# A change to a kernel

A Trainium2 kernel in Tile for eight cores. Each change is traced through the code before it is run; then its result is given, and at the end why.

## The inputs

From the reference program:

~~~python
kernel_name = 'mk_recurrent_d2_jaxref_r4_5bc175'
~~~

The reference program's inputs, by name, type and shape, before any split over the cores:

~~~text
L0_attn_x: bfloat16 [4, 1024, 256]
L0_attn_Wz: bfloat16 [256, 256]
L0_attn_bz: bfloat16 [256]
L0_attn_Wh: bfloat16 [256, 256]
L0_attn_bh: bfloat16 [256]
L0_ffn_gate_weight: bfloat16 [16, 256]
L0_ffn_e_bias: bfloat16 [16]
L0_ffn_gate_proj: bfloat16 [16, 128, 256]
L0_ffn_up_proj: bfloat16 [16, 128, 256]
L0_ffn_down_proj: bfloat16 [16, 256, 128]
L1_attn_theta: bfloat16 [16, 16]
L1_attn_W_c: bfloat16 [256, 256]
L1_attn_b_c: bfloat16 [256]
L1_ffn_router_w: bfloat16 [16, 256]
L1_ffn_correction_bias: bfloat16 [16]
L1_ffn_gate_w: bfloat16 [16, 256, 64]
L1_ffn_up_w: bfloat16 [16, 256, 64]
L1_ffn_down_w: bfloat16 [16, 64, 256]
L1_ffn_shared_gate_w: bfloat16 [512, 256]
L1_ffn_shared_up_w: bfloat16 [512, 256]
L1_ffn_shared_down_w: bfloat16 [256, 512]
~~~

## The kernel

This version passes the check below. Lines that stand in the diff are not repeated here, as marked.

~~~python
import numpy as np
import concourse.bass as bass
from concourse import mybir
from concourse.libnrt import (
    PhysicalAddress,
    get_dma_mask_from_physical,
    logical_to_physical_core_id,
)
from concourse.masks import make_identity
BF = mybir.dt.bfloat16
F32 = mybir.dt.float32
I32 = mybir.dt.int32
ACT = mybir.ActivationFunctionType
OP = mybir.AluOpType
AX = mybir.AxisListType
ENG = mybir.EngineType
MESH = ("core_a", "core_b")
GROUPS = [list(range(8))]
BIG = 3.0e38
TWO_PI = 6.283185307179586
TINY = 1.0e-30
def input_shard_spec():
    return {"L0_attn_x": (MESH, "hbm", None)}
def route(arm, rank):
    node = arm.node_id_4
    lg = arm.logical - arm.logical % 8 + rank
    src = logical_to_physical_core_id(arm.logical % 128, node & 1, trn_type="TRN2")
    dst = logical_to_physical_core_id(lg % 128, node & 1, trn_type="TRN2")
    pa = PhysicalAddress.from_phys(dst, node_id=node)
    return pa, get_dma_mask_from_physical(src, dst)
def kernel(tc, ins, outs):
    nc = tc.nc
    out = outs[0]
    x_d = ins["L0_attn_x"]
    pid = nc.partition_id()
    V, A, G, P, S = nc.vector, nc.scalar, nc.gpsimd, nc.tensor, nc.sync
    masks = np.zeros((8, 9), np.float32)
# ... lines 38 to 44 stand in the diff
        tc.tile_pool(name="w", bufs=1) as wp,
        tc.tile_pool(name="act", bufs=1) as ap,
        tc.tile_pool(name="rot", bufs=3) as rp,
        tc.tile_pool(name="small", bufs=2) as sp,
        tc.tile_pool(name="ps", bufs=2, space=bass.MemoryType.PSUM) as pp,
        tc.manual_schedule(),
    ):
        xt = ap.tile([128, 4, 256], BF, name="xt")
        for hf in range(2):
            A.dma_start(
                out=xt[:, 2 * hf : 2 * hf + 2, :],
                in_=x_d[0, 256 * hf : 256 * hf + 256, :].rearrange("(t p) c -> p t c", p=128),
            )
        ident = wp.tile([128, 128], BF, name="ident")
        make_identity(nc, ident[:])
        nhalf = wp.tile([128, 2], F32, name="nhalf")
        G.memset(nhalf[:], -0.5)
# ... lines 62 to 68 stand in the diff
                G.dma_start(out=t[:], in_=ins[name][:].rearrange("(k p) -> p k", p=128))
            return t
        def row(name, n):
            t = wp.tile([128, n], BF, name=name + "_r")
            G.dma_start(out=t[:], in_=ins[name][:].unsqueeze(0).to_broadcast([128, n]))
            return t
        gwT = wp.tile([128, 2, 16], BF, name="gwT")
        wzT = wp.tile([128, 2, 256], BF, name="wzT")
        whT = wp.tile([128, 2, 256], BF, name="whT")
        gpT = wp.tile([128, 2, 2048], BF, name="gpT")
        upT = wp.tile([128, 2, 2048], BF, name="upT")
        dnT = wp.tile([128, 1, 4096], BF, name="dnT")
        gp_f = flat("L0_ffn_gate_proj", "e i h -> (e i) h")
        up_f = flat("L0_ffn_up_proj", "e i h -> (e i) h")
        dn_f = flat("L0_ffn_down_proj", "e h i -> (e h) i")
        T_ = S.dma_start_transpose
        T_(out=gwT[:], in_=ins["L0_ffn_gate_weight"][:])
        T_(out=wzT[:], in_=ins["L0_attn_Wz"][:])
        T_(out=whT[:], in_=ins["L0_attn_Wh"][:])
        def l0_weights(lo, hi, what):
            s, s2 = slice(lo, hi), slice(2 * lo, 2 * hi)
            if "g" in what:
                T_(out=gpT[:, :, s], in_=gp_f[s, :])
                T_(out=upT[:, :, s], in_=up_f[s, :])
            if "d" in what:
                T_(out=dnT[:, :, s2], in_=dn_f[s2, :])
        l0_weights(0, 512, "g")
# ... lines 96 to 109 stand in the diff
            rs = sp.tile([128, 2], F32, name="rs" + tag, tag="rs")
            G.tensor_tensor(out=rs[:], in0=ve[:], in1=nhalf[:], op=OP.pow)
            return mv, rs
        def ln_apply(src, mv, rs, tag, dve_tiles):
            nm = sp.tile([128, 2], F32, name="nmr" + tag, tag="nmr")
            V.scalar_tensor_tensor(out=nm[:], in0=mv[:, :, 0], scalar=-1.0, in1=rs[:], op0=OP.mult, op1=OP.mult)
            xn = sp.tile([128, 2, 256], BF, name="xn" + tag, tag="xn")
            for t in range(2):
                if t in dve_tiles:
                    V.tensor_scalar(
                        out=xn[:, t, :], in0=src[:, t, :], scalar1=mv[:, t, 0:1], scalar2=rs[:, t : t + 1],
                        op0=OP.subtract, op1=OP.mult,
                    )
                else:
                    A.activation(xn[:, t, :], src[:, t, :], ACT.Identity, bias=nm[:, t : t + 1], scale=rs[:, t : t + 1])
            return xn
        def ln_transpose(xn, dst, hf, tag, eng):
            pt = pp.tile([128, 2, 2, 128], BF, name="pt" + tag, tag="m")
            for t in range(2):
                for k in range(2):
                    P.transpose(out=pt[:, k, t, :], in_=xn[:, t, 128 * k : 128 * k + 128], identity=ident[:])
            (V.tensor_copy if eng == "v" else A.copy)(
                dst[:, :, 256 * hf : 256 * hf + 256], pt[:].rearrange("p k t c -> p k (t c)")
            )
        def router_logits(xnT, wT, t0, nt, layer):
            tg = "L%d%d" % (layer, t0)
            lg = pp.tile([128, nt, 16], F32, name="lg" + tg, tag="m")
            for t in range(nt):
                for k in range(2):
# ... lines 139 to 154 stand in the diff
            hi = T([128, 4 * nt, 2], "hi")
# ... lines 156 to 184 stand in the diff
            if layer == 1:
# ... lines 186 to 206 stand in the diff
            tg = "L%d%d" % (layer, t0)
            n = nt * 128
            ctp = pp.tile([16, nt, 128], BF, name="ctp" + tg, tag=tag)
            for t in range(nt):
# ... lines 211 to 246 stand in the diff
        bb = ap.tile([128, 2, 512], F32, name="bb")
        hh = ap.tile([128, 2, 512], F32, name="hh")
        pres = []
        for hk in range(2):
            cs = slice(128 * hk, 128 * hk + 128)
            kz = pp.tile([128, 512], F32, name="kz%d" % hk, tag="y")
            for k in range(2):
                P.matmul(kz[:], lhsT=wzT[:, k, cs], rhs=xnT[:, k, :], start=k == 0, stop=k == 1)
            pre = pp.tile([128, 512], F32, name="pre%d" % hk, tag="m")
            for k in range(2):
                P.matmul(pre[:], lhsT=wh2[:, k, cs], rhs=xnT[:, k, :], start=k == 0, stop=k == 1)
            A.activation(tt[:, hk, :], kz[:], ACT.Tanh, bias=hbz[:, hk : hk + 1], scale=0.5)
# ... lines 259 to 306 stand in the diff
        G.tensor_copy(cbf[:], cb_r[:].unsqueeze(1).to_broadcast([128, 2, 16]))
        x1 = ap.tile([128, 4, 256], F32, name="x1")
        xn1T = ap.tile([128, 2, 512], BF, name="xn1T")
        cb1 = [None, None]
        ys = {}
        hws = {}
        def gate_up(L, hf, j):
            hs = slice(256 * hf, 256 * hf + 256)
            gu = pp.tile([128, 2, 2, 256], F32, name="gu%d" % L, tag="gu")
            for d, ws in ((0, (gpT, gw1, sgT)), (1, (upT, uw1, suT))):
                for e in range(2):
                    for k in range(2):
                        if L == 0:
                            c0 = 128 * (2 * j + e)
                            lhsT = ws[0][:, k, c0 : c0 + 128]
                        elif j < 4:
                            e0 = 4 * j + 2 * e
                            lhsT = ws[1][:, k, e0 : e0 + 2, :].rearrange("p e h -> p (e h)")
                        else:
                            c0 = 256 * (j - 4) + 128 * e
                            lhsT = ws[2][:, k, c0 : c0 + 128]
                        P.matmul(
                            gu[:, d, e, :], lhsT=lhsT, rhs=(xnT if L == 0 else xn1T)[:, k, hs], start=k == 0, stop=k == 1
                        )
            sg = rp.tile([128, 2, 256], BF, name="sg", tag="sg")
            A.activation(sg[:], gu[:, 0], ACT.Silu)
            hw = rp.tile([128, 2, 256], BF, name="hw", tag="hw", bufs=12)
            V.tensor_tensor(out=hw[:], in0=sg[:], in1=gu[:, 1], op=OP.mult)
            hws[L, hf, j] = hw
        def combine(L, hf, j, eng):
            hw = hws[L, hf, j]
            cb = (cb0 if L == 0 else cb1)[hf]
            eng.tensor_tensor(out=hw[:], in0=hw[:], in1=cb[:, 2 * j : 2 * j + 2, :], op=OP.mult)
        def down(L, hf, j, first=False, last=False):
            if first:
                ys[L, hf] = pp.tile([128, 2, 256], F32, name="y%d_%d" % (L, hf), tag="y")
            y, hw = ys[L, hf], hws[L, hf, j]
            for e in range(2):
                if L == 0:
                    rhs = dnT[:, 0, 256 * (2 * j + e) : 256 * (2 * j + e) + 256]
                else:
                    rhs = dw1[:, 2 * j + e, :] if j < 4 else sdT[:, 2 * (j - 4) + e, :]
                for t in range(2):
                    P.matmul(
                        y[:, t, :], lhsT=hw[:, e, 128 * t : 128 * t + 128], rhs=rhs,
                        start=first and e == 0 and t == 0, stop=last and e == 1 and t == 1, skip_group_check=True,
                    )
        def cdown(L, hf, j, first=False, last=False, eng=None):
            combine(L, hf, j, eng or G)
            down(L, hf, j, first, last)
        def half_angle(src, shape, nm):
            ni = rp.tile(shape, I32, name="ni" + nm, tag="ni%d" % len(shape), bufs=2)
            V.tensor_scalar(out=ni[:], in0=src, scalar1=1.0 / TWO_PI, scalar2=None, op0=OP.mult)
            rr = rp.tile(shape, F32, name="rr" + nm, tag="rr%d" % len(shape), bufs=2)
            V.scalar_tensor_tensor(out=rr[:], in0=ni[:], scalar=-TWO_PI, in1=src, op0=OP.mult, op1=OP.add)
            return rr
        def sin_sq(rr):
            A.activation(rr[:], rr[:], ACT.Sin, scale=0.5)
            A.activation(rr[:], rr[:], ACT.Square)
        ctn = ap.tile([128, 2], F32, name="ctn")
        ctp_ = ap.tile([128, 2], F32, name="ctp_")
        pT = ap.tile([128, 2, 512], BF, name="pT")
        def cos_theta():
            rr = half_angle(th_b[:], [128, 2], "th")
            sin_sq(rr)
            V.tensor_scalar(out=ctp_[:], in0=rr[:], scalar1=-2.0, scalar2=1.0, op0=OP.mult, op1=OP.add)
            V.tensor_scalar(out=ctn[:], in0=ctp_[:], scalar1=-2.0, scalar2=None, op0=OP.mult)
        def project(rr, hf):
            sin_sq(rr)
            for k in range(2):
                A.activation(
                    pT[:, k, 256 * hf : 256 * hf + 256], rr[:, k, :], ACT.Identity,
                    scale=ctn[:, k : k + 1], bias=ctp_[:, k : k + 1],
                )
        hb = ap.tile([128, 2, 512], BF, name="hb")
        hts = [None, None]
        def h_tokens(hf):
            hT = pp.tile([128, 2, 256], BF, name="hT%d" % hf, tag="m")
            for t in range(2):
                for hk in range(2):
                    c0 = 256 * hf + 128 * t
                    P.transpose(out=hT[:, t, 128 * hk : 128 * hk + 128], in_=hb[:, hk, c0 : c0 + 128], identity=ident[:])
            hts[hf] = rp.tile([128, 2, 256], BF, name="hts", tag="hts", bufs=2)
# ... lines 390 to 417 stand in the diff
        A.copy(hrow[:], hrow_p[:].rearrange("o k c -> o (k c)"))
        with tc.collective(replica_groups=GROUPS, shared_outs=[hall[0:8, :]], sems=1) as cc:
# ... lines 420 to 490 stand in the diff
                pa, mask = route(arm, (arm.logical % 8) ^ 1)
                cc.remote_dma(
                    pO[:], pT[:], remote_sem=cc.sems[0], pid=pa.pnc, routing_id=pa.rid, dma_engine_mask=mask
                )
                cc.wait_inc(cc.sems[0], bin(mask).count("1"), acquire=[pO[:]])
        g1 = ap.tile([128, 4, 256], F32, name="g1")
# ... lines 497 to 505 stand in the diff
            vp = pp.tile([128, 2, 256], F32, name="vp", tag="m")
            for t in range(2):
                c0 = 256 * (kp % 2) + 128 * t
                for k in range(2):
# ... lines 510 to 533 stand in the diff
            qs = slice(128 * qt, 128 * qt + 128)
            ss = pp.tile([128, 2, 512], F32, name="ss", tag="gu")
            for i, src in enumerate((pT, pO)):
                for k in range(2):
                    P.matmul(ss[:, i, :], lhsT=pT[:, k, qs], rhs=src[:, k, :], start=k == 0, stop=k == 1)
            mx = sp.tile([128, 1], F32, name="mx", tag="mx")
            V.tensor_reduce(out=mx[:], in_=ss[:].rearrange("p a c -> p (a c)"), axis=AX.X, op=OP.max)
            nm = sp.tile([128, 1], F32, name="nm", tag="nm")
            V.tensor_scalar(out=nm[:], in0=mx[:], scalar1=-0.25, scalar2=None, op0=OP.mult)
            pe = rp.tile([128, 8, 128], BF, name="pe", tag="pe", bufs=2)
            sm = sp.tile([128, 1], F32, name="sm", tag="sm")
            A.activation(
                pe[:].rearrange("p a c -> p (a c)"), ss[:].rearrange("p a c -> p (a c)"), ACT.Exp,
# ... lines 547 to 553 stand in the diff
            pts = rp.tile([128, 8, 128], BF, name="pts", tag="pts", bufs=2)
# ... lines 555 to 560 stand in the diff
            o = pp.tile([128, 256], F32, name="o", tag="y")
            for kt in range(8):
                P.matmul(o[:], lhsT=pts[:, kt, :], rhs=vv[:, kt, :], start=kt == 0, stop=kt == 7)
            on = rp.tile([128, 256], F32, name="on", tag="on", bufs=2)
            V.scalar_tensor_tensor(out=on[:], in0=o[:], scalar=ri[:], in1=g1[:, qt, :], op0=OP.mult, op1=OP.mult)
# ... lines 566 to 576 stand in the diff
            for arm in tc.SwitchCoreId([ENG.Pool, ENG.SP], n=256):
                rank = arm.logical % 8
                if rank == 0:
                    cc.wait_entry_barrier(synchronizes=[xg[:]])
                    total = 0
                    base = arm.logical
                    for r in range(1, 8):
                        node = arm.node_id_4
                        src = logical_to_physical_core_id((base + r) % 128, node & 1, trn_type="TRN2")
                        dst = logical_to_physical_core_id(base % 128, node & 1, trn_type="TRN2")
                        total += bin(get_dma_mask_from_physical(src, dst)).count("1")
                    for qt in range(4):
                        cc.wait_inc(cc.sems[qt], total, acquire=[xg[:, :, qt, :]])
                        S.dma_start(out=of[:, 0, qt], in_=xo[:, qt, :])
                        S.dma_start(out=of[:, 1:8, qt], in_=xg[:, :, qt, :])
                else:
                    pa, mask = route(arm, 0)
                    for qt in range(4):
                        cc.remote_dma(
                            xg[:, rank - 1, qt, :], xo[:, qt, :], remote_sem=cc.sems[qt],
                            pid=pa.pnc, routing_id=pa.rid, dma_engine_mask=mask,
                        )
~~~

## The check

Each version is built for the chip and then run in the instruction-level simulator with its race detector on. The run must end, and the outputs must be finite and agree with the reference within bounds. A version can fail by a data race, a semaphore race, a deadlock, NaN or inf, wrong values, a read of memory that it has not written, or a refusal by the build. The simulator fills memory that was never written with NaN and refuses most reads of bytes that still belong to an earlier tile. Tile gives a tile its slot at its first write; tiles of one tag take their slots in the order in which the code first writes them, while other ready work may be reordered; a deadlock over slots is found when the kernel is built.

## Change 1, to the kernel above

~~~diff
--- before.py
+++ after.py
@@ -38,7 +38,7 @@
     for r in range(8):
         masks[r, r - 1 if r % 2 else 8] = 1.0
     mask_d = nc.inline_tensor(masks, name="carry_mask")
-    cT_d = nc.dram_tensor("combT_scratch", [3, 16, 512], BF, kind="Internal")
+    cT_d = nc.dram_tensor("combT_scratch", [2, 16, 256], BF, kind="Internal")
     def flat(name, pat):
         return ins[name][:].rearrange(pat)
     with (
@@ -62,7 +62,15 @@
         tiny = wp.tile([128, 1], F32, name="tiny")
         V.memset(tiny[:], TINY)
         warm = wp.tile([128, 1], F32, name="warm")
-        A.activation(warm[:], tiny[:], ACT.Silu)
+        A.activation(warm[:], tiny[:], ACT.Sigmoid)
+        hall = ap.tile([9, 256], F32, name="hall")
+        V.memset(hall[:], 2.0)
+        gs = wp.tile([128, 4, 8], F32, name="gs")
+        V.memset(gs[:], -BIG)
+        top2 = wp.tile([128, 4, 4, 8], F32, name="top2")
+        V.memset(top2[:], 2.0e38)
+        top4 = wp.tile([128, 4, 2, 8], F32, name="top4")
+        V.memset(top4[:], 2.0e38)
         def vec2(name):
             t = wp.tile([128, 2], BF, name=name + "_b")
             with nc.allow_non_contiguous_dma(reason="bias columns"):
@@ -96,14 +104,29 @@
         l0_weights(512, 1024, "g")
         l0_weights(1024, 2048, "g")
         l0_weights(0, 1024, "d")
+        l0_weights(1024, 2048, "d")
         eb_r = row("L0_ffn_e_bias", 16)
         bz_b = vec2("L0_attn_bz")
         bh_b = vec2("L0_attn_bh")
-        def ln_stats(src, tag):
+        mw = wp.tile([9, 1], F32, name="mw")
+        with nc.allow_non_contiguous_dma(reason="mask column"):
+            G.dma_start(out=mw[:], in_=mask_d[bass.ds(pid, 1), :].rearrange("o n -> n o"))
+        cb_r = row("L1_ffn_correction_bias", 16)
+        bc_r = row("L1_attn_b_c", 256)
+        th_b = wp.tile([128, 2], BF, name="th_b")
+        with nc.allow_non_contiguous_dma(reason="theta columns"):
+            G.dma_start(
+                out=th_b[:],
+                in_=ins["L1_attn_theta"][:].rearrange("h d -> (h d)").rearrange("(k p) -> p k", p=128),
+            )
+        def ln_stats(src, tag, mid=None):
             st = sp.tile([128, 2, 6], F32, name="st" + tag, tag="st")
             mv = sp.tile([128, 2, 2], F32, name="mv" + tag, tag="mv")
             for t in range(2):
                 V.bn_stats(out=st[:, t, :], in_=src[:, t, :])
+            if mid:
+                mid()
+            for t in range(2):
                 V.bn_aggr(out=mv[:, t, :], in_=st[:, t, :])
             ve = sp.tile([128, 2], F32, name="ve" + tag, tag="ve")
             V.tensor_scalar(out=ve[:], in0=mv[:, :, 1], scalar1=1e-5, scalar2=None, op0=OP.add)
@@ -139,16 +162,22 @@
                     c0 = 128 * (t0 + t)
                     P.matmul(lg[:, t, :], lhsT=xnT[:, k, c0 : c0 + 128], rhs=wT[:, k, :], start=k == 0, stop=k == 1)
             sl = sp.tile([128, nt, 16], F32, name="sl" + tg, tag="sl")
-            A.activation(sl[:], lg[:], ACT.Silu, bias=tiny[:])
+            if layer == 0:
+                A.activation(sl[:], lg[:], ACT.Sigmoid)
+            else:
+                A.activation(sl[:], lg[:], ACT.Silu, bias=tiny[:])
             return lg, sl
         def router_pick(lg, sl, bias, t0, nt, layer):
             tg = "L%d%d" % (layer, t0)
             def T(shape, nm):
                 return sp.tile(shape, F32, name=nm + tg, tag=nm)
-            sc = T([128, nt, 16], "sc")
-            V.tensor_scalar(out=sc[:], in0=lg[:], scalar1=TINY, scalar2=None, op0=OP.add)
-            V.reciprocal(out=sc[:], in_=sc[:])
-            V.tensor_tensor(out=sc[:], in0=sc[:], in1=sl[:], op=OP.mult)
+            if layer == 0:
+                sc = sl
+            else:
+                sc = T([128, nt, 16], "sc")
+                V.tensor_scalar(out=sc[:], in0=lg[:], scalar1=TINY, scalar2=None, op0=OP.add)
+                V.reciprocal(out=sc[:], in_=sc[:])
+                V.tensor_tensor(out=sc[:], in0=sc[:], in1=sl[:], op=OP.mult)
             sb = T([128, nt, 16], "sb")
             V.tensor_tensor(out=sb[:], in0=sc[:], in1=bias, op=OP.add)
             v = sb[:].rearrange("p t (g a b) -> p (t g) a b", g=4, a=2, b=2)
@@ -156,29 +185,22 @@
             lo = T([128, 4 * nt, 2], "lo")
             V.tensor_tensor(out=hi[:], in0=v[:, :, :, 0], in1=v[:, :, :, 1], op=OP.max)
             V.tensor_tensor(out=lo[:], in0=v[:, :, :, 0], in1=v[:, :, :, 1], op=OP.min)
-            t1 = T([128, 4 * nt], "t1")
-            t2 = T([128, 4 * nt], "t2")
-            t3 = T([128, 4 * nt], "t3")
-            V.tensor_tensor(out=t1[:], in0=hi[:, :, 0], in1=hi[:, :, 1], op=OP.max)
-            V.tensor_tensor(out=t2[:], in0=hi[:, :, 0], in1=hi[:, :, 1], op=OP.min)
-            V.tensor_tensor(out=t3[:], in0=lo[:, :, 0], in1=lo[:, :, 1], op=OP.max)
-            V.tensor_tensor(out=t2[:], in0=t2[:], in1=t3[:], op=OP.max)
-            gs = T([128, nt, 8], "gs")
-            V.memset(gs[:], -BIG)
-            V.tensor_tensor(
-                out=gs[:, :, 0:4], in0=t1[:].rearrange("p (t g) -> p t g", t=nt),
-                in1=t2[:].rearrange("p (t g) -> p t g", t=nt), op=OP.add,
-            )
-            top = T([128, nt, 8], "top")
+            c3 = T([128, 4 * nt, 3], "c3")
+            V.tensor_tensor(out=c3[:, :, 0], in0=hi[:, :, 0], in1=hi[:, :, 1], op=OP.add)
+            V.tensor_tensor(out=c3[:, :, 1:3], in0=hi[:], in1=lo[:], op=OP.add)
+            V.tensor_reduce(
+                out=gs[:, 0:nt, 0:4], in_=c3[:].rearrange("p (t g) c -> p t g c", t=nt), axis=AX.X, op=OP.max
+            )
             rep = T([128, nt, 8], "rep")
             gm = T([128, nt, 4], "gm")
             tmp = T([128, nt, 16], "tmp")
             for t in range(nt):
-                V.max(out=top[:, t, :], in_=gs[:, t, :])
-            V.memset(top[:, :, 2:8], 2.0 * 1.0e38)
+                V.max(out=top2[:, t, 0, :], in_=gs[:, t, :])
             for t in range(nt):
-                V.match_replace(out=rep[:, t, :], in_to_replace=top[:, t, :], in_values=gs[:, t, :], imm_value=-BIG)
-            V.tensor_tensor(out=gm[:], in0=rep[:, :, 0:4], in1=gs[:, :, 0:4], op=OP.is_lt)
+                V.match_replace(
+                    out=rep[:, t, :], in_to_replace=top2[:, t, :, 0:2], in_values=gs[:, t, :], imm_value=-BIG
+                )
+            V.tensor_tensor(out=gm[:], in0=rep[:, :, 0:4], in1=gs[:, 0:nt, 0:4], op=OP.is_lt)
             gmb = gm[:].unsqueeze(3).to_broadcast([128, nt, 4, 4])
             tv = tmp[:].rearrange("p t (g a) -> p t g a", g=4)
             V.tensor_tensor(out=tv, in0=sb[:].rearrange("p t (g a) -> p t g a", g=4), in1=gmb, op=OP.mult)
@@ -186,21 +208,24 @@
                 off = T([128, nt, 4], "off")
                 V.tensor_scalar(out=off[:], in0=gm[:], scalar1=-1.0, scalar2=1.0e37, op0=OP.add, op1=OP.mult)
                 V.tensor_tensor(out=tv, in0=tv, in1=off[:].unsqueeze(3).to_broadcast([128, nt, 4, 4]), op=OP.add)
-            top4 = T([128, nt, 8], "top4")
             rep4 = T([128, nt, 16], "rep4")
             for t in range(nt):
-                V.max(out=top4[:, t, :], in_=tmp[:, t, :])
-            V.memset(top4[:, :, 4:8], 2.0 * 1.0e38)
+                V.max(out=top4[:, t, 0, :], in_=tmp[:, t, :])
             for t in range(nt):
-                V.match_replace(out=rep4[:, t, :], in_to_replace=top4[:, t, :], in_values=tmp[:, t, :], imm_value=-BIG)
+                V.match_replace(
+                    out=rep4[:, t, :], in_to_replace=top4[:, t, :, 0:4], in_values=tmp[:, t, :], imm_value=-BIG
+                )
             sel = T([128, nt, 16], "sel")
             V.tensor_tensor(out=sel[:], in0=rep4[:], in1=tmp[:], op=OP.is_lt)
+            cmb = sp.tile([128, nt, 16], BF, name="cmb" + tg, tag="cmb")
+            if layer == 0:
+                V.tensor_tensor(out=cmb[:], in0=sel[:], in1=sc[:], op=OP.mult)
+                return cmb, sel, sc
             V.tensor_tensor(out=sel[:], in0=sel[:], in1=sc[:], op=OP.mult)
             den = T([128, nt], "den")
             V.tensor_reduce(out=den[:], in_=sel[:], axis=AX.X, op=OP.add)
             V.tensor_scalar(out=den[:], in0=den[:], scalar1=1e-20, scalar2=None, op0=OP.add)
             V.reciprocal(out=den[:], in_=den[:])
-            cmb = sp.tile([128, nt, 16], BF, name="cmb" + tg, tag="cmb")
             V.tensor_tensor(out=cmb[:], in0=sel[:], in1=den[:].unsqueeze(2).to_broadcast([128, nt, 16]), op=OP.mult)
             return cmb
         def router_send(cmb, t0, nt, layer, tag):
@@ -211,36 +236,48 @@
                 P.transpose(out=ctp[:, t, :], in_=cmb[:, t, :], identity=ident[:])
             ct = sp.tile([16, n], BF, name="ct" + tg, tag="ct")
             A.copy(ct[:], ctp[:].rearrange("e t c -> e (t c)"))
-            row_d = cT_d[0] if layer == 0 else cT_d[1 + t0 // 2, :, 0:256]
-            (G if layer == 0 else S).dma_start(out=row_d, in_=ct[:])
-        def cb_load(layer, hf, eng):
             if layer == 0:
-                cb = rp.tile([128, 16, 256], BF, name="cb0%d" % hf, tag="cb0", bufs=2)
-                src = cT_d[0, :, 256 * hf : 256 * hf + 256].unsqueeze(0).to_broadcast([128, 16, 256])
-                eng.dma_start(out=cb[:], in_=src)
-            else:
-                cb = rp.tile([128, 8, 256], BF, name="cb1%d" % hf, tag="cb1", bufs=2)
-                pr = cT_d[1 + hf, :, 0:256].rearrange("(j two) c -> two j c", two=2)
-                for i in range(2):
-                    eng.dma_start(out=cb[64 * i : 64 * i + 64], in_=pr[i].unsqueeze(0).to_broadcast([64, 8, 256]))
+                rows = []
+                for h in range(2):
+                    rw = sp.tile([1, 16, 256], BF, name="row%d" % h, tag="row")
+                    S.dma_start(out=rw[:], in_=ct[:, 256 * h : 256 * h + 256].unsqueeze(0))
+                    rows.append(rw)
+                return rows
+            S.dma_start(out=cT_d[t0 // 2], in_=ct[:])
+            cb = rp.tile([128, 8, 256], BF, name="cb1" + tg, tag="cb1", bufs=2)
+            pr = cT_d[t0 // 2].rearrange("(j two) c -> two j c", two=2)
+            for i in range(2):
+                S.dma_start(out=cb[64 * i : 64 * i + 64], in_=pr[i].unsqueeze(0).to_broadcast([64, 8, 256]))
             return cb
+        cb0 = []
+        def cb_spread(h):
+            cb = rp.tile([128, 16, 256], BF, name="cb0%d" % h, tag="cb0", bufs=2)
+            G.partition_broadcast(
+                cb[:].rearrange("p e c -> p (e c)").bitcast(I32),
+                rows0[h][:].rearrange("p e c -> p (e c)").bitcast(I32),
+                channels=128,
+            )
+            cb0.append(cb)
         xnT = ap.tile([128, 2, 512], BF, name="xnT")
         xh = [xt[:, 0:2, :], xt[:, 2:4, :]]
-        stats = [ln_stats(xh[h], "a%d" % h) for h in range(2)]
-        for h in range(2):
-            xn = ln_apply(xh[h], *stats[h], "a%d" % h, (0,))
-            ln_transpose(xn, xnT, h, "a%d" % h, "va"[h])
+        stA = ln_stats(xh[0], "a0")
+        xns = []
+        stB = ln_stats(xh[1], "a1", mid=lambda: xns.append(ln_apply(xh[0], *stA, "a0", (0,))))
+        ln_transpose(xns[0], xnT, 0, "a0", "v")
+        ln_transpose(ln_apply(xh[1], *stB, "a1", (0,)), xnT, 1, "a1", "v")
         ebf = wp.tile([128, 4, 16], F32, name="ebf")
         hbz = wp.tile([128, 2], F32, name="hbz")
         hbh = wp.tile([128, 2], F32, name="hbh")
         bh2 = wp.tile([128, 2], F32, name="bh2")
+        t1 = ap.tile([128, 2, 512], F32, name="t1")
         wh2 = wp.tile([128, 2, 256], BF, name="wh2")
         G.tensor_copy(ebf[:], eb_r[:].unsqueeze(1).to_broadcast([128, 4, 16]))
         G.tensor_scalar(out=hbz[:], in0=bz_b[:], scalar1=0.5, scalar2=None, op0=OP.mult)
         G.tensor_scalar(out=hbh[:], in0=bh_b[:], scalar1=0.5, scalar2=None, op0=OP.mult)
-        G.tensor_scalar(out=bh2[:], in0=bh_b[:], scalar1=2.0, scalar2=None, op0=OP.mult)
+        G.tensor_scalar(out=bh2[:], in0=bh_b[:], scalar1=2.0, scalar2=1.0, op0=OP.mult, op1=OP.add)
         V.tensor_scalar(out=wh2[:], in0=whT[:], scalar1=2.0, scalar2=None, op0=OP.mult)
         lg0, sl0 = router_logits(xnT, gwT, 0, 4, 0)
+        A.activation(warm[:], tiny[:], ACT.Silu)
         tt = ap.tile([128, 2, 512], F32, name="tt")
         ts = ap.tile([128, 2, 512], F32, name="ts")
         aa = ap.tile([128, 2, 512], F32, name="aa")
@@ -259,48 +296,34 @@
             A.activation(ts[:, hk, :], pre[:], ACT.Tanh, bias=hbh[:, hk : hk + 1], scale=0.25)
             pres.append(pre)
             G.tensor_scalar(out=aa[:, hk, :], in0=tt[:, hk, :], scalar1=-0.5, scalar2=0.5, op0=OP.mult, op1=OP.add)
-            G.tensor_scalar(out=tt[:, hk, :], in0=tt[:, hk, :], scalar1=1.0, scalar2=None, op0=OP.add)
-        cmb0 = router_pick(lg0, sl0, ebf[:], 0, 4, 0)
-        router_send(cmb0, 0, 4, 0, "y")
-        cb0 = [cb_load(0, 0, G), cb_load(0, 1, S)]
+            G.tensor_scalar(out=t1[:, hk, :], in0=tt[:, hk, :], scalar1=1.0, scalar2=1.0, op0=OP.mult, op1=OP.add)
+            G.tensor_scalar(out=ts[:, hk, :], in0=ts[:, hk, :], scalar1=1.0, scalar2=1.0, op0=OP.mult, op1=OP.add)
+        cmb0, sel0, sc0 = router_pick(lg0, sl0, ebf[:], 0, 4, 0)
         def gru_bits(hk):
             V.scalar_tensor_tensor(
                 out=ts[:, hk, :], in0=pres[hk][:], scalar=bh2[:, hk : hk + 1], in1=ts[:, hk, :], op0=OP.add, op1=OP.max
             )
-            V.scalar_tensor_tensor(
-                out=bb[:, hk, :], in0=ts[:, hk, :], scalar=1.0, in1=tt[:, hk, :], op0=OP.add, op1=OP.mult
-            )
+            G.tensor_tensor(out=bb[:, hk, :], in0=ts[:, hk, :], in1=t1[:, hk, :], op=OP.mult)
         def gru_scan(hk, dst, init):
             V.tensor_tensor_scan(out=dst[:, hk, :], data0=aa[:, hk, :], data1=bb[:, hk, :], initial=init, op0=OP.mult, op1=OP.add)
-        l0_weights(1024, 2048, "d")
         rwT = wp.tile([128, 2, 16], BF, name="rwT")
-        T_(out=rwT[:], in_=ins["L1_ffn_router_w"][:])
         sgT = wp.tile([128, 2, 512], BF, name="sgT")
-        T_(out=sgT[:], in_=ins["L1_ffn_shared_gate_w"][:])
         suT = wp.tile([128, 2, 512], BF, name="suT")
-        T_(out=suT[:], in_=ins["L1_ffn_shared_up_w"][:])
         sdT = wp.tile([128, 4, 256], BF, name="sdT")
-        T_(out=sdT[:], in_=ins["L1_ffn_shared_down_w"][:])
         wcT = wp.tile([128, 2, 256], BF, name="wcT")
-        T_(out=wcT[:], in_=ins["L1_attn_W_c"][:])
         gw1 = wp.tile([128, 2, 16, 64], BF, name="gw1")
         uw1 = wp.tile([128, 2, 16, 64], BF, name="uw1")
         dw1 = wp.tile([128, 8, 256], BF, name="dw1")
-        for t, n in ((gw1, "L1_ffn_gate_w"), (uw1, "L1_ffn_up_w")):
-            for k in range(2):
-                S.dma_start(out=t[:, k], in_=ins[n][:, 128 * k : 128 * k + 128, :].rearrange("e p h -> p e h"))
-        S.dma_start(out=dw1[:], in_=flat("L1_ffn_down_w", "e h c -> (e h) c").rearrange("(j p) c -> p j c", p=128))
-        mw = wp.tile([9, 1], F32, name="mw")
-        with nc.allow_non_contiguous_dma(reason="mask column"):
-            G.dma_start(out=mw[:], in_=mask_d[bass.ds(pid, 1), :].rearrange("o n -> n o"))
-        cb_r = row("L1_ffn_correction_bias", 16)
-        bc_r = row("L1_attn_b_c", 256)
-        th_b = wp.tile([128, 2], BF, name="th_b")
-        with nc.allow_non_contiguous_dma(reason="theta columns"):
-            G.dma_start(
-                out=th_b[:],
-                in_=ins["L1_attn_theta"][:].rearrange("h d -> (h d)").rearrange("(k p) -> p k", p=128),
-            )
+        def l1_weights():
+            T_(out=rwT[:], in_=ins["L1_ffn_router_w"][:])
+            T_(out=sgT[:], in_=ins["L1_ffn_shared_gate_w"][:])
+            T_(out=suT[:], in_=ins["L1_ffn_shared_up_w"][:])
+            T_(out=sdT[:], in_=ins["L1_ffn_shared_down_w"][:])
+            T_(out=wcT[:], in_=ins["L1_attn_W_c"][:])
+            for t, n in ((gw1, "L1_ffn_gate_w"), (uw1, "L1_ffn_up_w")):
+                for k in range(2):
+                    S.dma_start(out=t[:, k], in_=ins[n][:, 128 * k : 128 * k + 128, :].rearrange("e p h -> p e h"))
+            S.dma_start(out=dw1[:], in_=flat("L1_ffn_down_w", "e h c -> (e h) c").rearrange("(j p) c -> p j c", p=128))
         identf = wp.tile([128, 128], F32, name="identf")
         G.tensor_copy(identf[:], ident[:])
         cbf = wp.tile([128, 2, 16], F32, name="cbf")
@@ -390,28 +413,31 @@
             A.mul(hts[hf][:], hT[:], 0.25)
         def residual0(hf):
             g0 = rp.tile([128, 2, 256], BF, name="gate0", tag="gate0", bufs=2)
-            A.activation(g0[:], ys[0, hf][:], ACT.Silu)
+            for t in range(2):
+                A.activation(g0[:, t, :], ys[0, hf][:, t, :], ACT.Silu, scale=rden[:, 2 * hf + t : 2 * hf + t + 1])
             x1h = x1[:, 2 * hf : 2 * hf + 2, :]
             V.tensor_tensor(out=g0[:], in0=g0[:], in1=hts[hf][:], op=OP.mult)
             V.tensor_tensor(out=x1h, in0=g0[:], in1=xh[hf], op=OP.add)
             return x1h
         hend = ap.tile([128, 2], F32, name="hend")
         hrow = ap.tile([1, 256], F32, name="hrow")
-        hall = ap.tile([9, 256], F32, name="hall")
         init = ap.tile([128, 2], F32, name="init")
+        rden = ap.tile([128, 4], F32, name="rden")
         gru_bits(0)
+        gru_bits(1)
         gate_up(0, 0, 0)
+        gate_up(0, 0, 1)
+        rows0 = router_send(cmb0, 0, 4, 0, "y")
+        l1_weights()
         gru_scan(0, hh, 2.0)
-        gate_up(0, 0, 1)
-        gru_bits(1)
         gate_up(0, 0, 2)
         gru_scan(1, hh, 2.0)
         V.tensor_copy(hend[:], hh[:, :, 511])
-        V.memset(hall[:], 2.0)
+        cb_spread(0)
         gate_up(0, 0, 3)
-        cos_theta()
+        V.tensor_tensor(out=sel0[:], in0=sel0[:], in1=sc0[:], op=OP.mult)
         gate_up(0, 0, 4)
-        gate_up(0, 0, 5)
+        V.tensor_reduce(out=rden[:], in_=sel0[:], axis=AX.X, op=OP.add)
         hrow_p = pp.tile([1, 2, 128], F32, name="hrow_p", tag="m")
         for hk in range(2):
             P.matmul(hrow_p[:, hk, :], lhsT=hend[:, hk : hk + 1], rhs=identf[:], start=True, stop=True)
@@ -420,71 +446,72 @@
             (recv,) = cc.sems
             inc = cc.remote_dma_broadcast_einops(hall[0:8, :], hrow[:], remote_sem=recv, repeat="R p f -> S (R p) f")
             cc.wait_inc(recv, inc, acquire=[hall[0:8, :]])
+        gate_up(0, 0, 5)
+        V.tensor_scalar(out=rden[:], in0=rden[:], scalar1=1e-20, scalar2=None, op0=OP.add)
+        cdown(0, 0, 0, first=True)
         gate_up(0, 0, 6)
+        V.reciprocal(out=rden[:], in_=rden[:])
+        cdown(0, 0, 1)
         gate_up(0, 0, 7)
-        cdown(0, 0, 0, first=True)
+        cos_theta()
+        cdown(0, 0, 2)
+        cdown(0, 0, 3, eng=V)
         gate_up(0, 1, 0)
-        cdown(0, 0, 1)
-        cdown(0, 0, 2)
         init_p = pp.tile([128, 2], F32, name="init_p", tag="m")
         for hk in range(2):
             P.matmul(init_p[:, hk : hk + 1], lhsT=hall[:, 128 * hk : 128 * hk + 128], rhs=mw[:], start=True, stop=True)
         V.tensor_copy(init[:], init_p[:])
+        cdown(0, 0, 4)
         gru_scan(0, hb, init[:, 0:1])
         gate_up(0, 1, 1)
+        cdown(0, 0, 5)
         gru_scan(1, hb, init[:, 1:2])
-        cdown(0, 0, 3, eng=V)
-        cdown(0, 0, 4)
         gate_up(0, 1, 2)
-        cdown(0, 0, 5)
         cdown(0, 0, 6)
+        cdown(0, 0, 7, last=True, eng=V)
         h_tokens(0)
         gate_up(0, 1, 3)
-        cdown(0, 0, 7, last=True, eng=V)
+        cb_spread(1)
         x1A = residual0(0)
         st = ln_stats(x1A, "b0")
         cdown(0, 1, 0, first=True)
         gate_up(0, 1, 4)
+        cdown(0, 1, 1)
         xn = ln_apply(x1A, *st, "b0", ())
-        cdown(0, 1, 1)
+        gate_up(0, 1, 5)
         cdown(0, 1, 2, eng=V)
-        gate_up(0, 1, 5)
+        h_tokens(1)
+        gate_up(0, 1, 6)
         ln_transpose(xn, xn1T, 0, "b0", "a")
         cdown(0, 1, 3)
-        h_tokens(1)
-        gate_up(0, 1, 6)
+        cdown(0, 1, 4)
+        gate_up(0, 1, 7)
         lgA, slA = router_logits(xn1T, rwT, 0, 2, 1)
+        cdown(0, 1, 5, eng=V)
+        cdown(0, 1, 6)
+        gate_up(1, 0, 4)
+        rrA = half_angle(xn1T[:, :, 0:256], [128, 2, 256], "xA")
+        cdown(0, 1, 7, last=True)
+        gate_up(1, 0, 5)
+        project(rrA, 0)
         cmbA = router_pick(lgA, slA, cbf[:], 0, 2, 1)
-        cdown(0, 1, 4)
-        cdown(0, 1, 5)
-        gate_up(0, 1, 7)
-        router_send(cmbA, 0, 2, 1, "m")
-        cb1[0] = cb_load(1, 0, S)
-        rrA = half_angle(xn1T[:, :, 0:256], [128, 2, 256], "xA")
-        cdown(0, 1, 6, eng=V)
-        gate_up(1, 0, 4)
-        cdown(0, 1, 7, last=True)
-        project(rrA, 0)
-        gate_up(1, 0, 5)
-        down(1, 0, 4, first=True)
         x1B = residual0(1)
         st = ln_stats(x1B, "b1")
+        down(1, 0, 4, first=True)
         gate_up(1, 0, 0)
+        cb1[0] = router_send(cmbA, 0, 2, 1, "m")
+        down(1, 0, 5)
         xn = ln_apply(x1B, *st, "b1", ())
-        down(1, 0, 5)
         gate_up(1, 0, 1)
+        gate_up(1, 0, 2)
         ln_transpose(xn, xn1T, 1, "b1", "a")
-        cdown(1, 0, 0)
-        gate_up(1, 0, 2)
+        gate_up(1, 0, 3)
         lgB, slB = router_logits(xn1T, rwT, 2, 2, 1)
         rrB = half_angle(xn1T[:, :, 256:512], [128, 2, 256], "xB")
+        project(rrB, 1)
+        cdown(1, 0, 0)
         cdown(1, 0, 1)
-        project(rrB, 1)
-        gate_up(1, 0, 3)
         cmbB = router_pick(lgB, slB, cbf[:], 2, 2, 1)
-        cdown(1, 0, 2)
-        router_send(cmbB, 2, 2, 1, "m")
-        cb1[1] = cb_load(1, 1, S)
         pO = ap.tile([128, 2, 512], BF, name="pO")
         with tc.collective(replica_groups=GROUPS, shared_outs=[pO[:]], sems=1, alternate_barrier_sems=True) as cc:
             for arm in tc.SwitchCoreId([ENG.Pool], n=256):
@@ -497,9 +524,19 @@
         bx = ap.tile([128, 4, 256], F32, name="bx")
         def gate1(hf):
             s = slice(2 * hf, 2 * hf + 2)
-            A.activation(g1[:, s, :], ys[1, hf][:], ACT.Silu)
-            G.tensor_tensor(out=bx[:, s, :], in0=g1[:, s, :], in1=bc_r[:].unsqueeze(1).to_broadcast([128, 2, 256]), op=OP.mult)
+            y = ys[1, hf][:]
+            if hf == 0:
+                A.activation(g1[:, s, :], y, ACT.Silu)
+            else:
+                A.activation(g1[:, s, :], y, ACT.Tanh, scale=0.5)
+                V.scalar_tensor_tensor(out=g1[:, s, :], in0=g1[:, s, :], scalar=1.0, in1=y, op0=OP.add, op1=OP.mult)
+            G.tensor_tensor(
+                out=bx[:, s, :], in0=g1[:, s, :], in1=bc_h[:, hf, :].unsqueeze(1).to_broadcast([128, 2, 256]), op=OP.mult
+            )
             G.tensor_tensor(out=bx[:, s, :], in0=bx[:, s, :], in1=x1[:, s, :], op=OP.add)
+        bc_h = wp.tile([128, 2, 256], BF, name="bc_h")
+        V.tensor_copy(bc_h[:, 0, :], bc_r[:])
+        V.tensor_scalar(out=bc_h[:, 1, :], in0=bc_r[:], scalar1=0.5, scalar2=None, op0=OP.mult)
         vv = ap.tile([128, 8, 256], BF, name="vv")
         def values(kp):
             src = pT if kp < 2 else pO
@@ -510,24 +547,21 @@
                     P.matmul(vp[:, t, :], lhsT=src[:, k, c0 : c0 + 128], rhs=wcT[:, k, :], start=k == 0, stop=k == 1)
             A.copy(vv[:, 2 * kp : 2 * kp + 2, :], vp[:])
         gate_up(1, 1, 4)
-        cdown(1, 0, 3, last=True)
+        cdown(1, 0, 2)
+        cdown(1, 0, 3, last=True, eng=V)
+        cb1[1] = router_send(cmbB, 2, 2, 1, "m")
         gate_up(1, 1, 5)
-        gate1(0)
         down(1, 1, 4, first=True)
         gate_up(1, 1, 0)
+        gate1(0)
         down(1, 1, 5)
         gate_up(1, 1, 1)
         values(0)
         gate_up(1, 1, 2)
         values(1)
-        cdown(1, 1, 0)
         gate_up(1, 1, 3)
-        cdown(1, 1, 1)
         values(2)
-        cdown(1, 1, 2)
         values(3)
-        cdown(1, 1, 3, last=True, eng=V)
-        gate1(1)
         xg = ap.tile([128, 7, 4, 256], BF, name="xg")
         xo = ap.tile([128, 4, 256], BF, name="xo")
         def scores(qt):
@@ -547,7 +581,7 @@
                 bias=nm[:], scale=0.25, accum_out=sm[:],
             )
             return pe, sm
-        def flip(pe, sm):
+        def flip(qt, pe, sm):
             pt = pp.tile([128, 8, 128], BF, name="ptp", tag="m")
             for kt in range(8):
                 P.transpose(out=pt[:, kt, :], in_=pe[:, kt, :], identity=ident[:])
@@ -555,6 +589,8 @@
             V.tensor_copy(pts[:, 0:4, :], pt[:, 0:4, :])
             A.copy(pts[:, 4:8, :], pt[:, 4:8, :])
             ri = sp.tile([128, 1], F32, name="ri", tag="ri")
+            if qt >= 2:
+                V.tensor_scalar(out=sm[:], in0=sm[:], scalar1=2.0, scalar2=None, op0=OP.mult)
             V.reciprocal(out=ri[:], in_=sm[:])
             return pts, ri
         def weigh(qt, pts, ri):
@@ -566,11 +602,14 @@
             V.tensor_tensor(out=xo[:, qt, :], in0=on[:], in1=bx[:, qt, :], op=OP.add)
         with tc.collective(replica_groups=GROUPS, shared_outs=[xg[:]], sems=4, alternate_barrier_sems=True) as cc:
             sc = [scores(0), scores(1)]
-            fl = flip(*sc[0])
+            for j in range(4):
+                cdown(1, 1, j, last=j == 3, eng=V if j == 3 else None)
+            gate1(1)
+            fl = flip(0, *sc[0])
             for qt in range(4):
                 if qt + 2 < 4:
                     sc.append(scores(qt + 2))
-                nxt = flip(*sc[qt + 1]) if qt < 3 else None
+                nxt = flip(qt + 1, *sc[qt + 1]) if qt < 3 else None
                 weigh(qt, *fl)
                 fl = nxt
             of = out[:].rearrange("b s c -> (b s) c").rearrange("(r q p) c -> p r q c", r=8, q=4, p=128)
~~~

### Trace

1. Diff, in order.
- `cT_d` shrinks to [2,16,256].
- The warm activation becomes Sigmoid; `hall`, `gs`, `top2`, `top4` are set once near the start.
- The "d" weights 1024..2048 and the `mw`, `cb_r`, `bc_r`, `th_b` loads move earlier; `ln_stats` gains `mid`.
- Layer 0 scores are a Sigmoid; `router_pick` gets a `c3` group sum and strided replace lists; layer 0 returns unnormalised `cmb`, `sel`, `sc`.
- `router_send` absorbs `cb_load`; layer 0 goes through `row` tiles (tag "row") and `partition_broadcast` into "cb0".
- GRU: `t1`, `ts`+1, `bh2`+1. `l1_weights` becomes a function. `rden` scales in `residual0`.
- Main sequence reordered. `gate1(1)` uses Tanh with `bc_h`; `flip` doubles `sm` for qt >= 2; the last combines move into the second collective.

2. Scratch bounds. Only layer 1 writes `cT_d[t0 // 2]`, with t0 = 0 and 2, so indices 0 and 1. `ct` has n = 2*128 = 256 columns on 16 partitions: [16,256] into [16,256]. The reads split 16 into (8,2), each [8,256] broadcast over 64 partitions. Nothing leaves the tensor.

3. Group score. `hi` and `lo` are the pair maximum and minimum for a = 0,1. The top-two sum of four is max(hi0+hi1, hi0+lo0, hi1+lo1). `c3[:,:,0]` holds the first and `c3[:,:,1:3]` the other two; all three columns are written before the reduce. The output `gs[:,0:nt,0:4]` leaves columns 4..7 at -BIG from the early memset. The algebra matches the removed `t1+t2`.

4. Replace lists: can columns 2..7 of a maximum leak in? `V.max` fills `top2[:,t,0,0:8]`; the list `top2[:,t,:,0:2]` takes two from row 0 and two from each of rows 1..3, which stay 2.0e38. That is eight values, two real. `top4[:,t,:,0:4]` takes four real and four of 2.0e38, also eight. For nt = 2 or 4, t stays below 4. The operand is 2-D in the free dimensions; the Trainium skill does not say that this instruction needs a flat list.

5. Layer 0 normalisation. `cmb = sel*sc` goes to the combine without division. Later `sel0 *= sc0`, the reduce gives `rden` [128,4], then +1e-20 and reciprocal, all before `residual0(0)`. Output y of (hf,t) holds tokens 128*(2hf+t) on partitions, and `scale=rden[:, 2*hf+t]` is that token's column. Down is linear in `cmb`, so Silu(y/den) is the old value. `sc0` aliases the "sl" tile; its last read is ahead of the layer 1 `sl` writes, and two slots exist.

6. GRU. Old: ts = max(pre+2bh, tanh), bb = (ts+1)*(tt+1). New: Pool turns ts into tanh+1, `bh2` is 2bh+1, V takes max(pre+2bh+1, tanh+1), and Pool multiplies by `t1 = tt+1`. `aa` still reads the unmodified `tt`. The Pool operands (`tt`, `ts`, `aa`, `t1`, `bb`) are SBUF; the PSUM operand `pres` is read by V, not by Pool, with one PSUM input. The values agree.

7. The row DMA: `in_=ct[:, 256*h : 256*h+256].unsqueeze(0)` into `rw` [1,16,256]. Does the source step partitions in a non-leading dimension? Its dims are 1, 16 (partitions), 256. The Trainium skill's DMA page warns that an SBUF-side pattern whose later dim steps whole partitions mis-addresses, the partition coming from dim 0. Here the leading dim has count 1; if the builder drops unit dims, dim 0 becomes the 16-partition step. The lines do not show whether the unit dim survives. This access remains a risk, not a proven failure. Destination bytes are 16*256*2 = 8192, equal to the source. h = 0,1 cover columns 0..511 of `ct`.

8. `cb_spread`. `rows0[h]` as I32 is [1,2048]; cb [128,16,256] BF as I32 is [128,2048], channels 128. Both are SBUF, legal for Pool. `rows0` is assigned by `router_send` before `cb_spread(0)`. `cb0[0]` is appended before `cdown(0,0,0)` and `cb0[1]` before `cdown(0,1,0)`. Pool's combine after it reads all 128 partitions; the Trainium skill demands a wait between Pool instructions where cores differ, and Tile tracks that read after write on `cb`.

9. Space, in bytes per partition. wp: 50936, with gp/up/dn 24576, gw1/uw1/dw1 12288 and `bc_h` 1024. ap: 71728, with six 4096 GRU tiles including `t1`, and `xg` 14336. rp: 62496, with cb0 16384, cb1 8192, hw 12288. sp: 12560*2 = 25120, of which "row" is 16384. Total 210280 against about 208 KiB, leaving about 2,500. Padding small tiles to 32 bytes costs about 1 KiB, so it fits, tightly.

10. PSUM slots: "y" 2, "m" 2, "gu" 2*2 banks, eight in all. Tag "m": pt, pt, lg0, pre0, pre1, then `hrow_p`; both `gru_bits` precede `hrow_p`. `lgA` stays live across gate_up and project, which do not use "m", and is read by `router_pick` before `ctp` of A. Tag "y": kz0, kz1, ctp, y00; y01 starts after `residual0(0)`; y10 after `residual0(1)`; y11 starts while y10 lives, two slots, and `gate1(0)` follows. `o` comes after `gate1(1)`. No cycle.

11. "hw" slots: six before the first `cdown`, then six at most around j = 6 and 7, later about four; 12 exist. "sm" and "pe": scores(2) comes after flip(0), so two are live.

12. Layer 1 tail. `gate1(1)`: (tanh(y/2)+1)*y = 2*silu(y); `bc_h[:,1]` halves the bias term, and `ri` = 1/(2*sm) for qt 2 and 3 halves the attention term. Tokens qt 2,3 are hf 1. `bc_h` is written before the first call. Accumulation for (1,1) starts at j=4 and ends at j=3; the first start clears the bank and t=1 overwrites there.

13. Moved names. `hall` row 8 is 2.0 from the early memset, rows 0..7 arrive by the collective's acquire before `init_p`. `hb` is scanned for both hk before `h_tokens(0)`. Both `project` calls precede the remote send of `pT`. `cb1[0]` and `cb1[1]` are set before their combines.

14. Weighing. Arithmetic, slots and ordering all close; space closes with under 3 KiB. The riskiest new access is the `unsqueeze(0)` row DMA, which closes only if its leading unit dim is dropped, leaving the 16-partition step leading. Should it fail, an out-of-row read or wrong values would come first. The forecast is a pass.

Verdict before the run: it passes the check (chance of passing: 68 in 100).

### Result

The version was refused by the build.

~~~text
ValueError: I-360: neuron-cc cannot compile the DMA traced at kernel.py:276. Its source access pattern on ctL00_357 is [[1, 1], [512, 16], [1, 256]] ([step, count] in elements, after Bass reshaped it to match the other side), starting at element 0. Dim 0 has a step of 1, but dim 0 on SB visits partitions, which are 512 elements apart in this tensor. To stay inside one partition, make that partition dim 0 with a count of 1 and put the steps in later dims, for example tile[p : p + 1, :].rearrange("o (a b) -> o a b", b=...). To visit several partitions, step a multiple of 512 elements, or issue one DMA for each step of dim 0.
~~~

## Trying a fix

Step 7 found it: the unit dim of `unsqueeze(0)` survives, giving `[1, 1]` before `[512, 16]` on `ctL00_357`, whose partitions are 512 elements apart. One DMA per row keeps partition `e` in dim 0 with count 1. The other printed `unsqueeze(0)` sources are DRAM.

~~~diff
--- before.py
+++ after.py
@@ -241,5 +241,6 @@
                 for h in range(2):
                     rw = sp.tile([1, 16, 256], BF, name="row%d" % h, tag="row")
-                    S.dma_start(out=rw[:], in_=ct[:, 256 * h : 256 * h + 256].unsqueeze(0))
+                    for e in range(16):
+                        S.dma_start(out=rw[:, e, :], in_=ct[e : e + 1, 256 * h : 256 * h + 256])
                     rows.append(rw)
                 return rows
~~~

Both sides become [1, 256], each inside one partition, and the 16 writes fill `rw` completely for each `h`. No tile or byte is added; 32 DMAs replace two, and `partition_broadcast` must wait for 16 of them. The build refused this version, so nothing was run, and a fault in the broadcast or the reordered main sequence may still be hidden. A pass is somewhat likelier than not. Chance of passing: 66 in 100.

The patched version passed the check.

The pass confirms that one DMA per row, with dim 0 on one partition, cures the refused operand; the patched version was not run on a chip. It gives up the single copy for each `h`: 32 DMAs replace two. "Step 7 found it" is too strong, since step 7 left open whether the unit dim survives.

## Why change 1 failed

The SBUF and DMA pages of the Trainium skill give the deciding rule: partitions come from dim 0 alone, and a later step runs on inside one partition's row. Before the change layer 0 sent `in_=ct[:]`, with the partitions in dim 0, to `cT_d[0]`. The `unsqueeze(0)` came only on the later read from that DRAM tensor, where dim 0 visits no partitions.

On a chip. The build refuses this version, so no program exists and nothing reaches a chip.

The trace in hindsight. Step 7 found the place and stopped short. It wrote the source dims as "1, 16 (partitions), 256", cited the rule that defeats them, and left the verdict to whether "the builder drops unit dims". Step 14 turned that open question into a forecast of a pass, though no printed line drops the dimension. Step 14 also expected "an out-of-row read or wrong values" first, where the refusal by the build came first. Step 1 is wrong on a side point: the last combines move into the third collective, the one that shares `xg`; the second shares `pO`.

Step 9 prints four pool figures that add up to its total of 210280, and about 208 KiB less that total is its margin of about 2,500 bytes; it lists only some of the tiles behind each figure. Step 10 says `y11` starts "while y10 lives" and that `gate1(0)` follows; that order stands in the code, and two "y" slots cover it.

The patched version passed the same check, so the check shows no second fault behind the first.

To carry over. When a DMA gains an SBUF operand reshaped with `unsqueeze` or `rearrange`, write out its [step, count] list. Check that it reaches several partitions only through dim 0, in steps of whole partitions, or that dim 0 has a count of 1 and the later dims stay inside that one partition's row. A unit dimension placed in front of several partitions moves them to dim 1.
